# A change to a kernel

A Trainium2 kernel in raw Bass. Each change is traced through the code before it is run; then its result is given, and at the end why.

## The inputs

From the reference program:

~~~python
kernel_name = 'mk_decoder_preln_d1_seqx_r4_de9f5f'
~~~

The reference program's inputs, by name, type and shape:

~~~text
x: float32 [16, 128, 256]
ctx_512: float32 [16, 128, 128]
L0_attn_Wq: float32 [8, 16, 256, 64]
L0_attn_bq: float32 [8, 16, 64]
L0_attn_Wk: float32 [8, 16, 256, 64]
L0_attn_bk: float32 [8, 16, 64]
L0_attn_Wv: float32 [8, 16, 256, 64]
L0_attn_bv: float32 [8, 16, 64]
L0_attn_Wo: float32 [8, 1024, 256]
L0_attn_bo: float32 [8, 256]
L0_attn_ln1_s: float32 [8, 256]
L0_attn_ln1_b: float32 [8, 256]
L0_attn_W1: float32 [8, 256, 1024]
L0_attn_b1: float32 [8, 1024]
L0_attn_W2: float32 [8, 1024, 256]
L0_attn_b2: float32 [8, 256]
L0_attn_ln2_s: float32 [8, 256]
L0_attn_ln2_b: float32 [8, 256]
L0_xattn_Wq: float32 [256, 256]
L0_xattn_bq: float32 [256]
L0_xattn_Wk: float32 [128, 256]
L0_xattn_bk: float32 [256]
L0_xattn_Wv: float32 [128, 256]
L0_xattn_bv: float32 [256]
L0_xattn_Wo: float32 [256, 256]
L0_xattn_bo: float32 [256]
L0_ffn_gate_w: float32 [8, 256]
L0_ffn_shared_gate: float32 [512, 256]
L0_ffn_shared_up: float32 [512, 256]
L0_ffn_shared_down: float32 [256, 512]
L0_ffn_r_gate: float32 [8, 512, 256]
L0_ffn_r_up: float32 [8, 512, 256]
L0_ffn_r_down: float32 [8, 256, 512]
~~~

## The kernel

This version passes the check below. Parts that the changes do not touch are left out, as marked.

~~~python
from contextlib import ExitStack
import concourse.bass as bass
from concourse import mybir
F32 = mybir.dt.float32
F32R = mybir.dt.float32r
U32 = mybir.dt.uint32
I32 = mybir.dt.int32
ALU = mybir.AluOpType
ACT = mybir.ActivationFunctionType
AX = mybir.AxisListType
P = 128
SEQS, SEQ, D = 16, 128, 256
KD = D // P
LAYERS, HEADS, HK, F = 8, 16, 64, 1024
HC = F // P
TS = 4
TOK = TS * SEQ
TILES = SEQS // TS
# ... lines 19 to 33 left out
PAIRS = HC // 2
def attention_stack(nc, X, ident, x, Wkvq, bkvq, Wo, bo, s1, c1, W1, b1, W2, b2, s2, c2):
    with ExitStack() as ctx:
        def sb(name, shape, dt=F32):
            return ctx.enter_context(nc.sbuf_tensor(name, shape, dt))
        def sem(name):
            return ctx.enter_context(nc.semaphore(name))
# ... lines 41 to 70 left out
        MV = sb("MV", [P, 2, TS, 2])
        RSTD = sb("RSTD", [P, 2, TS])
# ... lines 73 to 84 left out
        x_in = [sem(f"x_in{k}") for k in range(2)]
        staged = [sem(f"staged{s}") for s in range(RING)]
        ba_in = [sem(f"ba_in{h}") for h in range(2)]
        bo_in, b1_in, b2_in, wo_in, w2_in, ln1_in, ln2_in = (
            sem(n) for n in ("bo_in", "b1_in", "b2_in", "wo_in", "w2_in", "ln1_in", "ln2_in"))
        k_mm, v_mm, q_mm, y_mm, x1t_mm, h_mm, z_mm, xt_mm = (
            sem(n) for n in ("k_mm", "v_mm", "q_mm", "y_mm", "x1t_mm", "h_mm", "z_mm", "xt_mm"))
        b_neg, clipped, ex, log, inv, y_act, x1_hi, h_act, z_act, xt_hi = (
            sem(n) for n in ("b_neg", "clipped", "ex", "log", "inv", "y_act", "x1_hi", "h_act", "z_act", "xt_hi"))
        snap, kf, wq, kv_mul, sums, stat, denom, residue, recip, xt_lo, x1_lo = (
            sem(n) for n in ("snap", "kf", "wq", "kv_mul", "sums", "stat", "denom", "residue", "recip", "xt_lo", "x1_lo"))
        y_b, res1, mv1, x0, n1, z_b, res2, mv2, n2, mv0 = (
            sem(n) for n in ("y_b", "res1", "mv1", "x0", "n1", "z_b", "res2", "mv2", "n2", "mv0"))
        half_set, w_hi, w_lo, r1, r2, xn_s, xn, r0 = (
            sem(n) for n in ("half_set", "w_hi", "w_lo", "r1", "r2", "xn_s", "xn", "r0"))
        att, att_s, x1, x1_s = (sem(n) for n in ("att", "att_s", "x1", "x1_s"))
# ... lines 101 to 107 left out
        block = ctx.enter_context(nc.Block())
        @block.sync
        def _(sp):
# ... lines 111 to 121 left out
            def load_ln(dst, scale, bias, layer, done):
                sp.dma_start(dst[:, 0, :], scale[bass.ds(layer, 1), :].to_broadcast([P, D])).then_inc(done, 16)
                sp.dma_start(dst[:, 1, :], bias[bass.ds(layer, 1), :].to_broadcast([P, D])).then_inc(done, 16)
            def load_row(dst, b, layer, done):
                sp.dma_start(dst[:, :], b[bass.ds(layer, 1), :].to_broadcast([P, D])).then_inc(done, 16)
# ... lines 127 to 178 left out
        def _(pool):
            def split_piece(layer, k, first):
# ... lines 181 to 193 left out
                nc.gpsimd.tensor_tensor(hi, src, ONE[:, :].to_broadcast(src.shape), ALU.mult).then_inc(w_hi, 1)
                pool.wait_ge(w_hi, layer * PIECES + (k + 1))
                nc.gpsimd.tensor_tensor(lo, src, hi.bitcast(F32), ALU.subtract).then_inc(w_lo, 1)
            def rstd(out, var, eps, var_sem, var_value, done, value):
                pool.wait_ge(var_sem, var_value)
                nc.gpsimd.tensor_tensor(out, var, eps[:, 0:out.shape[1]], ALU.add).then_inc(done, 1)
# ... lines 200 to 206 left out
            def normed_input(l, t):
# ... lines 208 to 213 left out
                nc.gpsimd.tensor_tensor(r, r, bcast(LN2P[:, 0, :], TS), ALU.mult).then_inc(xn_s, 1)
                pool.wait_ge(xn_s, g + 1)
                nc.gpsimd.tensor_tensor(X[:, t * TS:(t + 1) * TS, :], r, bcast(LN2P[:, 1, :], TS),
                                        ALU.add).then_inc(xn, 1)
            def slot(l, t, load=False):
# ... lines 219 to 230 left out
                if tile:
# ... lines 232 to 236 left out
                    nc.gpsimd.tensor_tensor(r, r, bcast(LN1P[:, 0, :], TS), ALU.mult).then_inc(x1_s, 1)
                    pool.wait_ge(x1_s, g + 1)
                    nc.gpsimd.tensor_tensor(r, r, bcast(LN1P[:, 1, :], TS), ALU.add).then_inc(x1, 1)
# ... lines 240 to 242 left out
            for k in range(HC):
                if k == 0 or k == 2:
                    for t in range(TILES)[:1] if k == 0 else range(1, TILES):
                        bs = slice(t * TS, (t + 1) * TS)
# ... lines 247 to 260 left out
        def _(pe):
# ... lines 262 to 324 left out
            def slot(l, t):
# ... lines 326 to 336 left out
                if tile:
# ... lines 338 to 341 left out
                    pe.wait_ge(att, g * PAIRS + 3)
                    down(WO, ATT, (0, 2), range(HC - 2))
                    pe.wait_ge(att, g * PAIRS + 4)
# ... lines 345 to 396 left out
        def _(act):
# ... lines 398 to 518 left out
        def _(dve):
            def by_seq(ap):
                return ap.rearrange("p c (b s) -> p (c b) s", b=TS)
            def features(l, t, p):
                n, b = (l * TILES + t) * PAIRS + p, p % 2
                dve.wait_ge(ex, n + 1)
                nc.vector.tensor_scalar(EX[:, b, 2:4, :], EX[:, b, 2:4, :], -1.0, 1.0, ALU.add, ALU.add).then_inc(snap, 1)
# ... lines 526 to 528 left out
                for i in range(2):
                    c = 2 * p + i
                    nc.vector.scalar_tensor_tensor(EX[:, b, 2 + i, :], PS[:, KB + i, :], BUP[:, 0, c:c + 1],
                                                   EX[:, b, 2 + i, :], ALU.add, ALU.max).then_inc(kf, 1)
                nc.vector.tensor_scalar(EX[:, b, 4:6, :], EX[:, b, 4:6, :], -1.0, 1.0, ALU.add, ALU.add).then_inc(snap, 1)
                dve.wait_ge(snap, 2 * n + 2)
                for i in range(2):
                    c = 2 * p + i
                    nc.vector.scalar_tensor_tensor(EX[:, b, 4 + i, :], PS[:, QB + i, :], BUP[:, 2, c:c + 1],
                                                   EX[:, b, 4 + i, :], ALU.add, ALU.max).then_inc(wq, 1)
            def sums_of(l, t, p, normed1=None, biased2=None):
                n, b = (l * TILES + t) * PAIRS + p, p % 2
                for i in range(2):
# ... lines 542 to 544 left out
                    nc.vector.scalar_tensor_tensor(EX[:, b, i, :], PS[:, VB + i, :], BA[:, 1, c:c + 1],
                                                   EX[:, b, 2 + i, :], ALU.add, ALU.mult).then_inc(kv_mul, 1)
# ... lines 547 to 551 left out
                nc.vector.tensor_reduce(SUMS[:, b, :], by_seq(EX[:, b, 0:4, :]), AX.X, ALU.add).then_inc(sums, 1)
            def denominators(l, t, p):
# ... lines 554 to 556 left out
                nc.vector.tensor_scalar(sumk, sumk, TINY, 1.0 / EPS_ATT, ALU.max, ALU.mult).then_inc(stat, 1)
# ... lines 558 to 562 left out
                nc.vector.tensor_tensor(q, q, spread(ES[:, b, :], SEQ), ALU.add).then_inc(denom, 1)
                if at_least(l, t, 1) or p > 1:
                    dve.wait_ge(att, n - 1)
                nc.vector.scalar_tensor_tensor(CC[:, b, :], kvs, 1.0 / EPS_ATT, ES[:, b, :], ALU.mult,
                                               ALU.mult).then_inc(stat, 1)
                dve.wait_ge(stat, n * 4 + 3)
                nc.vector.tensor_tensor(CE[:, b, :], CC[:, b, :], ES[:, b, :], ALU.mult).then_inc(stat, 1)
            def newton(l, t, p, between=None):
                n, b = (l * TILES + t) * PAIRS + p, p % 2
                dve.wait_ge(inv, n + 1)
                nc.vector.tensor_tensor(EX[:, b, 4:6, :], EX[:, b, 4:6, :], INV[:, b, :, :], ALU.mult).then_inc(residue, 1)
# ... lines 574 to 576 left out
                nc.vector.scalar_tensor_tensor(INV[:, b, :, :], EX[:, b, 4:6, :], 2.0, INV[:, b, :, :], ALU.subtract,
                                               ALU.mult).then_inc(recip, 1)
            def input_lo(j):
                dve.wait_ge(xt_hi, j + 1)
                nc.vector.tensor_tensor(XTLO[:, :, :], PS[:, KB:KB + 2, :], XTHI[:, :, :].bitcast(F32),
                                        ALU.subtract).then_inc(xt_lo, 1)
            def hidden_lo(g):
                dve.wait_ge(x1_hi, g + 1)
                nc.vector.tensor_tensor(X1LO[:, :, :], PS[:, KB:KB + 2, :], X1HI[:, :, :].bitcast(F32),
                                        ALU.subtract).then_inc(x1_lo, 1)
            def biased(mm, value, bias, bias_in, layer, t, free, done):
# ... lines 588 to 592 left out
                nc.vector.tensor_tensor(T[:, :, :], Ytm[:, :, :], bcast(bias[:, :], TS), ALU.add).then_inc(done, 1)
            def residual(w, value, gelu, add, res):
                dve.wait_ge(gelu, value)
                nc.vector.tensor_tensor(R[:, w, :, :], T[:, :, :], add, ALU.add).then_inc(res, 1)
# ... lines 597 to 664 left out
            def norm_input(t):
                dve.wait_ge(r0, 2 * t + 2)
# ... lines 667 to 671 left out
            def input_statistics(t):
                if t < 2:
                    dve.wait_ge(x_in[t], 16 if t == 0 else 16 * (TILES - 1))
                for b in range(t * TS, (t + 1) * TS):
                    ins = nc.vector.bn_stats(ST0[:, b, :], X[:, b, :])
# ... lines 677 to 687 left out
            for p in range(PAIRS):
# ... lines 689 to 693 left out
                if p < TILES - 1:
                    norm_input(p + 1)
                if p == 0:
                    newton(0, 0, p)
            input_lo(1)
            slot(0, 0)
            slot(0, 1)
            with dve.Fori(0, LAYERS - 1, 1) as l:
                for t in range(2, TILES + 2):
# ... lines 703 to 708 stand in the diff
E, FF = 8, 512
FC = FF // P
RT = SEQS + E - 1
ROWS = RT * P
class FeedForward:
    def __init__(self, nc, ctx):
        def sb(name, shape):
            return ctx.enter_context(nc.sbuf_tensor(name, shape, F32))
        self.WGU = sb("WGU", [P, E, 2, KD, FF])
        self.WD = sb("WD", [P, E, FC, D])
# ... lines 719 to 729 stand in the diff
            return ctx.enter_context(nc.sbuf_tensor(name, shape, dt))
        def sem(name):
            return ctx.enter_context(nc.semaphore(name))
        XIN = sb("XIN", [P, SEQS, D])
        CTXS = sb("CTXS", [P, SEQS, CTX])
        WQ = sb("XWQ", [P, KD, D])
        WK = sb("XWK", [P, D])
        WV = sb("XWV", [P, D])
        WOX = sb("XWO", [P, KD, D])
# ... lines 739 to 745 left out
        MV = sb("XMV", [P, SEQS, 2])
        RSTD = sb("XRSTD", [P, SEQS])
# ... lines 748 to 756 left out
        E = sb("XE", [P, 2, CH, SEQ])
# ... lines 758 to 765 left out
        PARTS = (slice(0, TS), slice(TS, SEQS))
        x_in = [sem(f"xx_in{k}") for k in range(2)]
        w_in, bias_in = (sem(n) for n in ("xw_in", "xbias_in"))
        set0, ones_set, v0, r0, mask_set, kx = (sem(n) for n in ("xset0", "xones_set", "xv0", "xr0", "xmask_set", "xkx"))
        prep, z, mx, sh, rd, o, v1, ob, upd = (
            sem(n) for n in ("xprep", "xz", "xmx", "xsh", "xrd", "xo", "xv1", "xob", "xupd"))
        zct_mm, qk_mm, v_mm, s_mm, pt_mm, pv_mm, ot_mm, p_mm = (
            sem(n) for n in ("xzct_mm", "xqk_mm", "xv_mm", "xs_mm", "xpt_mm", "xpv_mm", "xot_mm", "xp_mm"))
        zct, qt, kt, e, et, ot = (sem(n) for n in ("xzct", "xqt", "xkt", "xe", "xet", "xot"))
        block = ctx.enter_context(nc.Block())
        @block.sync
        def _(sp):
            def load_inputs(k):
                bs = PARTS[k]
                sp.dma_start(XIN[:, bs, :], x[bs, :, :].rearrange("b s d -> s b d")).then_inc(x_in[k], 16)
                sp.dma_start(CTXS[:, bs, :], ctx_in[bs, :, :].rearrange("b s d -> s b d")).then_inc(x_in[k], 16)
            load_inputs(0)
            sp.dma_start(WQ[:, :, :], Wq.rearrange("(c p) n -> p c n", p=P)).then_inc(w_in, 16)
            sp.dma_start(WK[:, :], Wk).then_inc(w_in, 16)
            sp.dma_start(WV[:, :], Wv).then_inc(w_in, 16)
            sp.dma_start(WOX[:, :, :], Wo.rearrange("(c p) n -> p c n", p=P)).then_inc(w_in, 16)
            load_inputs(1)
            sp.dma_start(BQ[:, :], bq.rearrange("(c p) -> p c", p=P), allow_slow_non_contiguous=True).then_inc(bias_in, 16)
            sp.dma_start(BK[:, :], bk.rearrange("(c p) -> p c", p=P), allow_slow_non_contiguous=True).then_inc(bias_in, 16)
            sp.dma_start(BV[:, :], bv.unsqueeze(0).to_broadcast([P, D])).then_inc(bias_in, 16)
            sp.dma_start(BOX[:, :], bo.unsqueeze(0).to_broadcast([P, D])).then_inc(bias_in, 16)
            def rows(w):
                return w.rearrange("(c p) n -> p c n", p=P)
            sp.dma_start(ffn.GT[:, :, :], rows(a["L0_ffn_gate_w"]), allow_slow_non_contiguous=True
                         ).then_inc(ffn.shared_in, 16)
            for m, n in enumerate(("gate", "up")):
                sp.dma_start(ffn.SGU[:, m, :, :], rows(a["L0_ffn_shared_" + n])).then_inc(ffn.shared_in, 16)
            sp.dma_start(ffn.SD[:, :, :], rows(a["L0_ffn_shared_down"])).then_inc(ffn.shared_in, 16)
            sp.wait_ge(ffn.zero_set, 1)
            sp.dma_start(ffn.rows_in[:, :].rearrange("(u p) d -> p u d", p=P), bcast(ffn.ZERO[:, :], RT)
                         ).then_inc(ffn.zeroed, 16)
            for e in range(a["L0_ffn_r_gate"].shape[0]):
                for m, n in enumerate(("gate", "up")):
                    sp.dma_start(ffn.WGU[:, e, m, :, :], rows(a["L0_ffn_r_" + n][e, :, :])).then_inc(ffn.routed_in, 16)
# ... lines 805 to 815 stand in the diff
            nc.gpsimd.affine_select(out=MASK[:, :, :], in_=MASK[:, :, :], compare_op=ALU.is_ge, fill=0.0, base=XK - 1,
                                    pattern=[[XK, CH], [0, SEQ]], channel_multiplier=-1).then_inc(mask_set, 1)
            def rstd(k):
                bs = PARTS[k]
                pool.wait_ge(prep, 3 * k + 3)
                nc.gpsimd.tensor_scalar(RSTD[:, bs], MV[:, bs, 1], 1e-5, None, ALU.add).then_inc(v0, 1)
                pool.wait_ge(v0, k + 1)
                nc.gpsimd.tensor_tensor(RSTD[:, bs], RSTD[:, bs], HALF[:, bs], ALU.pow).then_inc(r0, 1)
            rstd(0)
            pool.wait_ge(mask_set, 2)
            def apart(i, j, c):
                u = (2 * i + j) * KD + c
                pool.wait_ge(kt, 2 * i + (j + 1))
                if not (type(i) is int and u < 2):
                    pool.wait_ge(s_mm, u - 1)
                nc.gpsimd.tensor_tensor(KX[:, c, :, :], bcast(KT[:, j, c, :], CH), MASK[:, :, :], ALU.mult).then_inc(kx, 1)
            apart(0, 0, 0)
            apart(0, 0, 1)
            rstd(1)
            apart(0, 1, 0)
            apart(0, 1, 1)
            with pool.Fori(1, SEQS // 2, 1) as i:
                for j in range(2):
                    for c in range(KD):
                        apart(i, j, c)
# ... lines 841 to 853 left out
        def _(pe):
            def turn_inputs(b, j):
# ... lines 856 to 860 left out
                nc.tensor.transpose(A[:, 2 * P:3 * P], CSEQ[:, j, :], ident[:, :]).then_inc(zct_mm, 1)
# ... lines 862 to 915 left out
            def run(i, j):
# ... lines 917 to 934 left out
                if before:
                    pe.wait_ge(upd, b)
# ... lines 937 to 948 left out
        def _(act):
            def inputs(b, j):
                act.wait_ge(zct_mm, b + 1)
                nc.scalar.copy(ZT[:, j, :, :], A[:, 0:2 * P].rearrange("p (c t) -> p c t", c=KD))
                nc.scalar.copy(CT[:, j, :], A[:, 2 * P:3 * P]).then_inc(zct, 1)
            def qk(b, j):
                act.wait_ge(qk_mm, b + 1)
                for c in range(KD):
                    ins = nc.scalar.activation(KT[:, j, c, :], A[:, (2 + c) * P:(3 + c) * P], ACT.Identity,
                                               bias=BK[:, c:c + 1])
                ins.then_inc(kt, 1)
                for c in range(KD):
                    ins = nc.scalar.activation(QT[:, j, c, :], A[:, c * P:(c + 1) * P], ACT.Identity, bias=BQ[:, c:c + 1])
                ins.then_inc(qt, 1)
            def weights(b, c):
                act.wait_ge(sh, b * KD + (c + 1))
                nc.scalar.activation(E[:, c, :, :], E[:, c, :, :], ACT.Exp, scale=XK ** -0.5).then_inc(e, 1)
            def turned_weights(b, c):
                act.wait_ge(pt_mm, b * KD + (c + 1))
                nc.scalar.copy(ET[:, c, :, :], PT[:, :].rearrange("p (h s) -> p h s", h=CH)).then_inc(et, 1)
            def turned_output(b, j):
                act.wait_ge(ot_mm, b + 1)
                nc.scalar.copy(OT[:, j, :, :], B[:, 256:512].rearrange("p (c t) -> p c t", c=KD)).then_inc(ot, 1)
            def run(i, j):
                b, before, after, after2 = step(i, j)
                k = 1 - j
                turned_weights(b, 0)
                if after:
                    qk(b + 1, k)
                weights(b, 1)
                turned_weights(b, 1)
                if before:
                    turned_output(b - 1, k)
                if after:
                    weights(b + 1, 0)
                if after2:
                    inputs(b + 2, j)
            act.wait_ge(bias_in, 64)
            inputs(0, 0)
            qk(0, 0)
            inputs(1, 1)
            weights(0, 0)
            steps(act, run)
            turned_output(SEQS - 1, 1)
        @block.vector
        def _(dve):
            def normed(b, j):
# ... lines 996 to 998 left out
                nc.vector.tensor_scalar(Z[:, j, :], X[:, b, :], MV[:, b, 0:1], RSTD[:, bass.ds(b, 1)], ALU.subtract,
                                        ALU.mult).then_inc(z, 1)
            def values(b, j):
                dve.wait_ge(v_mm, b + 1)
                nc.vector.tensor_tensor(V1[:, j, :, 0:XK], A[:, 0:D].rearrange("p (h k) -> p h k", h=XH),
                                        BV[:, :].rearrange("p (h k) -> p h k", h=XH), ALU.add).then_inc(v1, 1)
            def shifted(b, c):
# ... lines 1006 to 1008 left out
                nc.vector.tensor_reduce(MX[:, c, :], scores, AX.X, ALU.max).then_inc(mx, 1)
                dve.wait_ge(mx, u + 1)
                nc.vector.tensor_tensor(E[:, c, :, :], scores, spread(MX[:, c, :], SEQ), ALU.subtract).then_inc(sh, 1)
            def output(b, j, c):
# ... lines 1013 to 1017 left out
                nc.vector.tensor_tensor(O[:, j, c * P:(c + 1) * P].rearrange("p (h k) -> p h k", h=CH),
                                        out[:, :, 0:XK], spread(RD[:, c, :], XK), ALU.mult).then_inc(o, 1)
            def update(b):
                dve.wait_ge(p_mm, b + 1)
                dve.wait_ge(ob, b + 1)
                nc.vector.tensor_tensor(X[:, b, :], X[:, b, :], B[:, 256:512], ALU.add).then_inc(upd, 1)
            def run(i, j):
                b, before, after, after2 = step(i, j)
                k = 1 - j
                nc.vector.tensor_tensor(X[:, b, :], X[:, b, :], BOX[:, :], ALU.add).then_inc(ob, 1)
# ... lines 1028 to 1038 left out
            def prepare(k):
                bs = PARTS[k]
                dve.wait_ge(x_in[k], 32)
                nc.vector.tensor_tensor(X[:, bs, :], X[:, bs, :], XIN[:, bs, :], ALU.add).then_inc(prep, 1)
                dve.wait_ge(prep, 3 * k + 1)
                for b in range(bs.start, bs.stop):
                    ins = nc.vector.bn_stats(ST[:, b, :], X[:, b, :])
                ins.then_inc(prep, 1)
                dve.wait_ge(prep, 3 * k + 2)
                for b in range(bs.start, bs.stop):
                    ins = nc.vector.bn_aggr(MV[:, b, :], ST[:, b, :])
                ins.then_inc(prep, 1)
            prepare(0)
            dve.wait_ge(r0, 1)
# ... lines 1053 to 1056 left out
            dve.wait_ge(bias_in, 64)
            values(0, 0)
            shifted(0, 0)
            dve.wait_ge(r0, 2)
            dve.wait_ge(prep, 6)
            steps(dve, run)
            update(SEQS - 1)
def mixture(nc, X, ident, out, ffn):
    with ExitStack() as ctx:
# ... lines 1066 to 1081 stand in the diff
        ST = sb("RST", [P, SEQS, 6])
        MV = sb("RMV", [P, SEQS, 2])
        RSTD = sb("RRSTD", [P, SEQS])
        HALF = sb("RHALF", [P, SEQS])
        BEFORE = sb("BEFORE", [P, P])
        ONES = sb("RONES", [P, P])
        IOTE = sb("IOTE", [P, SEQS, E])
        IOT128 = sb("IOT128", [P, E, SEQS])
        IOTU = sb("IOTU", [P, RT, E])
        LG = sb("LG", [P, SEQS, E])
        MXL = sb("MXL", [P, SEQS])
        SC = sb("SC", [P, SEQS])
        PICK = sb("PICK", [P, SEQS, E])
        IDX = sb("IDX", [P, SEQS])
        OH = sb("OH", [P, SEQS, E])
        TOTS = sb("TOTS", [P, SEQS, E])
        BASE = sb("BASE", [P, SEQS + 1, E])
        MORE = sb("MORE", [P, E, SEQS])
        NT = sb("NT", [P, E])
        START = sb("START", [P, E + 1])
        PAST = sb("PAST", [P, RT, E])
        EIDF = sb("EIDF", [P, RT])
        RB = sb("RB", [P, E])
# ... lines 1105 to 1118 stand in the diff
            nc.gpsimd.memset(ONES[:, :], 1.0)
            nc.gpsimd.memset(BASE[:, 0, :], 0.0)
            nc.gpsimd.memset(START[:, 0:1], 0.0)
            nc.gpsimd.iota(IOTE[:, :, :], pattern=[[0, SEQS], [1, E]], base=0, channel_multiplier=0,
                           allow_small_or_imprecise_dtypes=True)
            nc.gpsimd.iota(IOT128[:, :, :], pattern=[[0, E], [P, SEQS]], base=0, channel_multiplier=0,
                           allow_small_or_imprecise_dtypes=True)
            nc.gpsimd.iota(IOTU[:, :, :], pattern=[[1, RT], [0, E]], base=0, channel_multiplier=0,
                           allow_small_or_imprecise_dtypes=True)
            nc.gpsimd.memset(BEFORE[:, :], 1.0).then_inc(consts, 1)
            pool.wait_ge(consts, 1)
            nc.gpsimd.affine_select(out=BEFORE[:, :], in_=BEFORE[:, :], compare_op=ALU.is_ge, fill=0.0, base=-1,
                                    pattern=[[1, P]], channel_multiplier=-1).then_inc(before_set, 1)
            pool.wait_ge(prep, 2)
# ... lines 1133 to 1144 stand in the diff
                pool.indirect_dma_start(out=ffn.rows_in[:, :], out_offset=bass.IndirectOffsetOnAxis(ROW[:, b:b + 1], 0),
                                        in_=ZN[:, b, :], in_offset=None).then_inc(scattered, 16)
            pool.wait_ge(scattered, 16 * SEQS)
        @block.tensor
        def _(pe):
            def turn_rows(q):
                pe.wait_ge(zn, q + 1)
                if q >= 2:
                    pe.wait_ge(zg, q - 1)
                for kc in range(KD):
                    for b in range(TS):
                        ins = nc.tensor.transpose(PSX[:, 2 + 2 * (q % 2) + kc, b * P:(b + 1) * P],
                                                  ZN[:, q * TS + b, kc * P:(kc + 1) * P], ident[:, :])
                ins.then_inc(zt_mm, 1)
            def logits(q):
                pe.wait_ge(zg, q + 1)
                for b in range(TS):
                    s = q * TS + b
                    for kc in range(KD):
                        ins = nc.tensor.matmul(PSX[:, 6, s * E:(s + 1) * E], ZG[:, q, kc, b * P:(b + 1) * P],
                                               GT[:, kc, :], start=(kc == 0), stop=(kc == KD - 1))
                return ins
            def gate_up(q, c):
                n = q * FC + c
                for m, (done, read) in enumerate(((g_mm, sg), (u_mm, hs))):
                    if n >= 2:
                        pe.wait_ge(read, n - 1)
                    for kc in range(KD):
                        ins = nc.tensor.matmul(PSX[:, 2 + 2 * (c % 2) + m, :], SGU[:, m, kc, c * P:(c + 1) * P],
                                               ZG[:, q, kc, :], start=(kc == 0), stop=(kc == KD - 1))
                    ins.then_inc(done, 1)
            def counts():
                pe.wait_ge(before_set, 1)
# ... lines 1178 to 1180 left out
                nc.tensor.matmul(PSX[:, 7, P:2 * P], ONES[:, :], ohs, start=True, stop=True).then_inc(pre_mm, 1)
            def down(q):
                pe.wait_ge(hs, (q + 1) * FC)
                if q > 0:
                    pe.wait_ge(upd, q)
# ... lines 1186 to 1191 left out
            pe.wait_ge(ffn.shared_in, 64)
# ... lines 1193 to 1209 left out
        @block.scalar
        def _(act):
            for q in range(TILES):
                act.wait_ge(zt_mm, q + 1)
                nc.scalar.copy(ZG[:, q, :, :], PSX[:, 2 + 2 * (q % 2):4 + 2 * (q % 2), :]).then_inc(zg, 1)
            act.wait_ge(mxl, 1)
            nc.scalar.activation(SC[:, :], MXL[:, :], ACT.Sigmoid).then_inc(sc, 1)
            for n in range(TILES * FC):
                c = n % FC
                act.wait_ge(g_mm, n + 1)
                if n >= 2:
                    act.wait_ge(hs, n - 1)
                nc.scalar.activation(SGS[:, c % 2, :], PSX[:, 2 + 2 * (c % 2), :], ACT.Silu).then_inc(sg, 1)
        @block.vector
        def _(dve):
            for b in range(SEQS):
                ins = nc.vector.bn_stats(ST[:, b, :], X[:, b, :])
            ins.then_inc(prep, 1)
            dve.wait_ge(prep, 1)
            for b in range(SEQS):
                ins = nc.vector.bn_aggr(MV[:, b, :], ST[:, b, :])
            ins.then_inc(prep, 1)
            dve.wait_ge(r0, 1)
# ... lines 1233 to 1239 stand in the diff
            def then(ins):
                steps[0] += 1
                ins.then_inc(step, 1)
                dve.wait_ge(step, steps[0])
            dve.wait_ge(consts, 1)
            dve.wait_ge(lg_mm, 1)
            then(nc.vector.tensor_copy(LG[:, :, :], PSX[:, 6, 0:P].rearrange("p (b e) -> p b e", e=E)))
            nc.vector.tensor_reduce(MXL[:, :], LG[:, :, :], AX.X, ALU.max).then_inc(mxl, 1)
            dve.wait_ge(mxl, 1)
            then(nc.vector.tensor_tensor(PICK[:, :, :], LG[:, :, :], spread(MXL[:, :], E), ALU.is_lt))
            then(nc.vector.scalar_tensor_tensor(PICK[:, :, :], PICK[:, :, :], float(E), IOTE[:, :, :], ALU.mult, ALU.add))
            then(nc.vector.tensor_reduce(IDX[:, :], PICK[:, :, :], AX.X, ALU.min))
            nc.vector.tensor_tensor(OH[:, :, :], IOTE[:, :, :], spread(IDX[:, :], E), ALU.is_equal).then_inc(oh, 1)
            dve.wait_ge(pre_mm, 1)
            then(nc.vector.tensor_copy(TOTS[:, :, :], PSX[:, 7, P:2 * P].rearrange("p (b e) -> p b e", e=E)))
            for b in range(SEQS):
                then(nc.vector.tensor_tensor(BASE[:, b + 1, :], BASE[:, b, :], TOTS[:, b, :], ALU.add))
            then(nc.vector.tensor_tensor(MORE[:, :, :], spread(BASE[:, SEQS, :], SEQS), IOT128[:, :, :], ALU.is_gt))
            then(nc.vector.tensor_reduce(NT[:, :], MORE[:, :, :], AX.X, ALU.add))
            for e in range(E):
                then(nc.vector.tensor_tensor(START[:, e + 1:e + 2], START[:, e:e + 1], NT[:, e:e + 1], ALU.add))
            then(nc.vector.tensor_tensor(PAST[:, :, :], bcast(START[:, 1:E + 1], RT), IOTU[:, :, :], ALU.is_le))
            then(nc.vector.tensor_reduce(EIDF[:, :], PAST[:, :, :], AX.X, ALU.add))
            then(nc.vector.tensor_scalar(EID[:, :], EIDF[:, :], float(E - 1), None, ALU.min))
            then(nc.vector.tensor_scalar(RB[:, :], START[:, 0:E], float(P), None, ALU.mult))
            then(nc.vector.tensor_tensor(POS[:, :, :], BASE[:, 0:SEQS, :], bcast(RB[:, :], SEQS), ALU.add))
            then(nc.vector.tensor_tensor(POS[:, :, :], POS[:, :, :], PSX[:, 7, 0:P].rearrange("p (b e) -> p b e", e=E),
                                         ALU.add))
            dve.wait_ge(oh, 1)
            then(nc.vector.tensor_tensor(POS[:, :, :], POS[:, :, :], OH[:, :, :], ALU.mult))
            then(nc.vector.tensor_reduce(POSF[:, :], POS[:, :, :], AX.X, ALU.add))
            nc.vector.tensor_copy(ROW[:, :], POSF[:, :]).then_inc(row, 1)
            def gated(q, c):
# ... lines 1273 to 1277 left out
                nc.vector.tensor_tensor(HS[:, c, :], SGS[:, c % 2, :], PSX[:, 3 + 2 * (c % 2), :],
                                        ALU.mult).then_inc(hs, 1)
            def added(q):
                dve.wait_ge(o_mm, q + 1)
                for b in range(2):
                    x2 = X[:, q * TS + 2 * b:q * TS + 2 * b + 2, :]
                    ins = nc.vector.tensor_tensor(x2, x2, PSX[:, b, :].rearrange("p (s d) -> p s d", s=2), ALU.add)
                ins.then_inc(upd, 1)
            for q in range(TILES):
                for c in range(FC):
                    gated(q, c)
# ... lines 1289 to 1295 stand in the diff
        def sem(name):
            return ctx.enter_context(nc.semaphore(name))
        WGU, WD = ffn.WGU, ffn.WD
        XU = sb("XU", [P, 2, D])
        XTU = sb("XTU", [P, 2, KD, P])
        SG = sb("SG", [P, 2, FF])
# ... lines 1302 to 1307 stand in the diff
        xt, sg, ac, at, ou = (sem(n) for n in ("uxt", "sg", "ac", "at", "ou"))
        PAIRS = RT // 2
        block = ctx.enter_context(nc.Block())
        @block.sync
        def _(sp):
            def load(i, j):
# ... lines 1314 to 1336 stand in the diff
        def _(pe):
            def turn_input(i, j):
                u = 2 * i + j
                pe.wait_ge(xu_in[j], 16 * i + 16)
                if not (type(i) is int and u == 0):
                    pe.wait_ge(xt, u)
                for kc in range(KD):
                    ins = nc.tensor.transpose(PSX[:, 6, kc * P:(kc + 1) * P], XU[:, j, kc * P:(kc + 1) * P], ident[:, :])
                ins.then_inc(xt_mm, 1)
            def gate_up(i, j):
                u = 2 * i + j
                e = nc.tensor.value_load(EID[0:1, bass.ds(u, 1)], min_val=0, max_val=E - 1)
                pe.wait_ge(xt, u + 1)
                for m, done in enumerate((g_mm, u_mm)):
                    if not (type(i) is int and i == 0):
                        pe.wait_ge((sg, ac)[m], u - 1)
                    for kc in range(KD):
                        ins = nc.tensor.matmul(PSX[:, 2 * m + j, :], XTU[:, j, kc, :], WGU[:, e, m, kc, :],
                                               start=(kc == 0), stop=(kc == KD - 1))
                    ins.then_inc(done, 1)
            def turn_hidden(i, j):
# ... lines 1358 to 1361 left out
                for c in range(FC):
                    ins = nc.tensor.transpose(PSX[:, 4, c * P:(c + 1) * P], AC[:, j, c * P:(c + 1) * P], ident[:, :])
# ... lines 1364 to 1384 left out
            pe.wait_ge(ffn.routed_in, 16 * 3 * E)
# ... lines 1386 to 1395 left out
        def _(act):
            def evac_input(i, j):
                act.wait_ge(xt_mm, 2 * i + (j + 1))
                nc.scalar.copy(XTU[:, j, :, :], PSX[:, 6, 0:D].rearrange("p (c t) -> p c t", c=KD)).then_inc(xt, 1)
            def silu(i, j):
                u = 2 * i + j
                act.wait_ge(g_mm, u + 1)
                nc.scalar.activation(SG[:, j, :], PSX[:, j, :], ACT.Silu).then_inc(sg, 1)
            def evac_hidden(i, j):
                act.wait_ge(at_mm, 2 * i + (j + 1))
                nc.scalar.copy(AT[:, j, :, :], PSX[:, 4, :].rearrange("p (c t) -> p c t", c=FC)).then_inc(at, 1)
            def pair(i, more):
                evac_hidden(i, 0)
                silu(i, 1)
                evac_input(i + 1, 0)
                evac_hidden(i, 1)
                silu(i + 1, 0)
                if more:
                    evac_input(i + 1, 1)
            evac_input(0, 0)
            evac_input(0, 1)
            silu(0, 0)
            with act.Fori(0, PAIRS - 1, 1) as i:
                pair(i, True)
            pair(PAIRS - 1, False)
            evac_hidden(PAIRS, 0)
        @block.vector
        def _(dve):
            def product(i, j):
                u = 2 * i + j
                dve.wait_ge(sg, u + 1)
                dve.wait_ge(u_mm, u + 1)
                nc.vector.tensor_tensor(AC[:, j, :], SG[:, j, :], PSX[:, 2 + j, :], ALU.mult).then_inc(ac, 1)
            def result(i, j, first):
                u = 2 * i + j
                dve.wait_ge(o_mm, u + 1)
                if not first:
                    dve.wait_ge(stored[j], 16 * i)
                nc.vector.tensor_copy(OU[:, j, :], PSX[:, 5 + 2 * j, 0:D]).then_inc(ou, 1)
            def pair(i, first):
                product(i, 1)
                result(i, 0, first)
                product(i + 1, 0)
                result(i, 1, first)
            product(0, 0)
            pair(0, True)
# ... lines 1442 to 1474 stand in the diff
        ident = ctx.enter_context(nc.sbuf_tensor("ident", [P, P], F32))
        ident_set = ctx.enter_context(nc.semaphore("ident_set"))
        with nc.Block() as block:
            @block.gpsimd
            def _(pool):
                nc.gpsimd.memset(ident[:, :], 0.0).then_inc(ident_set, 1)
                pool.wait_ge(ident_set, 1)
                nc.gpsimd.affine_select(out=ident[:, :], in_=ident[:, :], compare_op=ALU.not_equal, fill=1.0, base=0,
                                        pattern=[[-1, P]], channel_multiplier=1).then_inc(ident_set, 1)
                pool.wait_ge(ident_set, 2)
        attention_stack(nc, X, ident, a["x"], *(a["L0_attn_" + n] for n in (
            "Wkvq", "bkvq", "Wo", "bo", "ln1_s", "ln1_b", "W1", "b1", "W2", "b2", "ln2_s", "ln2_b")))
        with ExitStack() as late:
            ffn = FeedForward(nc, late)
            cross_attention(nc, X, ident, ffn, a, a["x"], a["ctx_512"], *(a["L0_xattn_" + n] for n in (
                "Wq", "bq", "Wk", "bk", "Wv", "bv", "Wo", "bo")))
            mixture(nc, X, ident, out, ffn)
# ... lines 1492 to 1521 left out
~~~

## The check

Each version is built for the chip and then run in the instruction-level simulator with its race detector on. The run must end, and the outputs must be finite and agree with the reference within bounds. A version can fail by a data race, a semaphore race, a deadlock, NaN or inf, wrong values, a read of memory that it has not written, or a refusal by the build. The simulator fills memory that was never written with NaN and refuses most reads of bytes that still belong to an earlier tile.

## Change 1, to the kernel above

~~~diff
--- before.py
+++ after.py
@@ -703,6 +703,7 @@
                     slot(l, t)
             for t in range(2, TILES + 2):
                 slot(LAYERS - 1, t)
+ROW_W = D + 16
 XH, XK = 16, 16
 CH = P // XK
 CTX = 128
@@ -719,11 +720,10 @@
         self.SGU = sb("SGU", [P, 2, KD, FF])
         self.SD = sb("SD", [P, FC, D])
         self.GT = sb("GT", [P, KD, E])
-        self.ZERO = sb("ZERO", [P, D])
-        self.rows_in = nc.dram_tensor("rows_in", (ROWS, D), F32, kind="Internal").ap()
-        self.rows_out = nc.dram_tensor("rows_out", (ROWS, D), F32, kind="Internal").ap()
-        self.shared_in, self.routed_in, self.zero_set, self.zeroed = (
-            ctx.enter_context(nc.semaphore(n)) for n in ("shared_in", "routed_in", "zero_set", "zeroed"))
+        self.ZERO = sb("ZERO", [P, ROW_W])
+        self.rows_in = nc.dram_tensor("rows_in", (ROWS, ROW_W), F32, kind="Internal").ap()
+        self.shared_in, self.routed_in, self.zero_set, self.zeroed, self.shared_out = (
+            ctx.enter_context(nc.semaphore(n)) for n in ("shared_in", "routed_in", "zero_set", "zeroed", "shared_out"))
 def cross_attention(nc, X, ident, ffn, a, x, ctx_in, Wq, bq, Wk, bk, Wv, bv, Wo, bo):
     with ExitStack() as ctx:
         def sb(name, shape, dt=F32):
@@ -805,11 +805,14 @@
                 sp.dma_start(ffn.WD[:, e, :, :], rows(a["L0_ffn_r_down"][e, :, :])).then_inc(ffn.routed_in, 16)
         @block.gpsimd
         def _(pool):
-            nc.gpsimd.memset(ffn.ZERO[:, :], 0.0).then_inc(ffn.zero_set, 1)
+            nc.gpsimd.memset(ffn.ZERO[:, :], 0.0).then_inc(set0, 1)
+            pool.wait_ge(set0, 1)
+            nc.gpsimd.iota(ffn.ZERO[:, D:D + 1].bitcast(I32), pattern=[[0, 1]], base=SEQS * P, channel_multiplier=0
+                           ).then_inc(ffn.zero_set, 1)
             nc.gpsimd.memset(HALF[:, :], -0.5).then_inc(set0, 1)
             nc.gpsimd.memset(MASK[:, :, :], 1.0).then_inc(set0, 1)
             nc.gpsimd.memset(V1[:, :, :, XK:XK + 1], 1.0).then_inc(ones_set, 1)
-            pool.wait_ge(set0, 2)
+            pool.wait_ge(set0, 3)
             nc.gpsimd.affine_select(out=MASK[:, :, :], in_=MASK[:, :, :], compare_op=ALU.is_ge, fill=0.0, base=0,
                                     pattern=[[-XK, CH], [0, SEQ]], channel_multiplier=1).then_inc(mask_set, 1)
             pool.wait_ge(mask_set, 1)
@@ -1066,16 +1069,15 @@
         EID = ctx.enter_context(nc.sbuf_tensor("EID", [P, RT], I32))
         ROW = ctx.enter_context(nc.sbuf_tensor("ROW", [P, SEQS], U32))
         PSX = ctx.enter_context(nc.psum_tensor("PSX", [P, 8, 512], F32))
-        route(nc, X, ident, ffn, EID, ROW, PSX)
-        experts(nc, ident, ffn, EID, PSX)
-        combine(nc, X, ffn.rows_out, ROW, out)
-def route(nc, X, ident, ffn, EID, ROW, PSX):
+        route(nc, X, ident, ffn, EID, ROW, PSX, out)
+        experts(nc, ident, ffn, EID, PSX, out)
+def route(nc, X, ident, ffn, EID, ROW, PSX, out):
     with ExitStack() as ctx:
         def sb(name, shape, dt=F32):
             return ctx.enter_context(nc.sbuf_tensor(name, shape, dt))
         def sem(name):
             return ctx.enter_context(nc.semaphore(name))
-        ZN = sb("ZN", [P, SEQS, D])
+        ZN = sb("ZN", [P, SEQS, ROW_W])
         ZG = sb("ZG", [P, TILES, KD, TOK])
         SGS = sb("SGS", [P, 2, TOK])
         HS = sb("HS", [P, FC, TOK])
@@ -1105,14 +1107,20 @@
         POS = sb("POS", [P, SEQS, E])
         POSF = sb("POSF", [P, SEQS])
         SGU, SD, GT = ffn.SGU, ffn.SD, ffn.GT
-        consts, before_set, v0, r0, xs, scattered = (
-            sem(n) for n in ("rconsts", "before_set", "rv0", "rr0", "rxs", "scattered"))
+        consts, before_set, v0, r0, xs, scattered, token = (
+            sem(n) for n in ("rconsts", "before_set", "rv0", "rr0", "rxs", "scattered", "rtoken"))
         zt_mm, lg_mm, pre_mm, g_mm, u_mm, o_mm = (
             sem(n) for n in ("rzt_mm", "lg_mm", "pre_mm", "rg_mm", "ru_mm", "ro_mm"))
         zg, sc, sg = (sem(n) for n in ("zg", "sc", "rsg"))
         prep, zn, step, oh, row, mxl, hs, upd = (
             sem(n) for n in ("rprep", "rzn", "rstep", "roh", "rrow", "rmxl", "rhs", "rupd"))
         block = ctx.enter_context(nc.Block())
+        @block.sync
+        def _(sp):
+            for q in range(TILES):
+                sp.wait_ge(upd, q + 1)
+                sp.dma_start(out[q * TS:(q + 1) * TS, :, :].rearrange("b s d -> s b d"), X[:, q * TS:(q + 1) * TS, :]
+                             ).then_inc(ffn.shared_out, 16)
         @block.gpsimd
         def _(pool):
             nc.gpsimd.memset(HALF[:, :], -0.5)
@@ -1133,12 +1141,15 @@
             nc.gpsimd.tensor_scalar(RSTD[:, :], MV[:, :, 1], 1e-5, None, ALU.add).then_inc(v0, 1)
             pool.wait_ge(v0, 1)
             nc.gpsimd.tensor_tensor(RSTD[:, :], RSTD[:, :], HALF[:, :], ALU.pow).then_inc(r0, 1)
+            nc.gpsimd.iota(ZN[:, :, D:ROW_W].bitcast(I32), pattern=[[P, SEQS], [0, ROW_W - D]], base=0, channel_multiplier=1
+                           ).then_inc(token, 1)
             pool.wait_ge(sc, 1)
             pool.wait_ge(zt_mm, TILES)
             for b in range(SEQS):
-                ins = nc.gpsimd.tensor_tensor(ZN[:, b, :], ZN[:, b, :], SC[:, b:b + 1].to_broadcast([P, D]), ALU.mult)
+                ins = nc.gpsimd.tensor_tensor(ZN[:, b, 0:D], ZN[:, b, 0:D], SC[:, b:b + 1].to_broadcast([P, D]), ALU.mult)
             ins.then_inc(xs, 1)
             pool.wait_ge(xs, 1)
+            pool.wait_ge(token, 1)
             pool.wait_ge(row, 1)
             pool.wait_ge(ffn.zeroed, 16)
             for b in range(SEQS):
@@ -1233,7 +1244,7 @@
             dve.wait_ge(prep, 2)
             for q in range(TILES):
                 for b in range(q * TS, (q + 1) * TS):
-                    ins = nc.vector.tensor_scalar(ZN[:, b, :], X[:, b, :], MV[:, b, 0:1], RSTD[:, b:b + 1], ALU.subtract,
+                    ins = nc.vector.tensor_scalar(ZN[:, b, 0:D], X[:, b, :], MV[:, b, 0:1], RSTD[:, b:b + 1], ALU.subtract,
                                                   ALU.mult)
                 ins.then_inc(zn, 1)
             steps = [0]
@@ -1289,7 +1300,7 @@
                     if c == 0 and q > 0:
                         added(q - 1)
             added(TILES - 1)
-def experts(nc, ident, ffn, EID, PSX):
+def experts(nc, ident, ffn, EID, PSX, out):
     with ExitStack() as ctx:
         def sb(name, shape, dt=F32):
             return ctx.enter_context(nc.sbuf_tensor(name, shape, dt))
@@ -1302,6 +1313,8 @@
         AC = sb("AC", [P, 2, FF])
         AT = sb("AT", [P, 2, FC, P])
         OU = sb("OU", [P, 2, D])
+        TOKEN = sb("TOKEN", [P, RT])
+        token_in = sem("token_in")
         xu_in = [sem(f"xu_in{j}") for j in range(2)]
         stored = [sem(f"stored{j}") for j in range(2)]
         xt_mm, g_mm, u_mm, at_mm, o_mm = (sem(n) for n in ("uxt_mm", "g_mm", "u_mm", "at_mm", "o_mm"))
@@ -1314,23 +1327,25 @@
                 u = 2 * i + j
                 if not (type(i) is int and i == 0):
                     sp.wait_ge(xt_mm, u - 1)
-                sp.dma_start(XU[:, j, :], ffn.rows_in[bass.ds(u * P, P), :]).then_inc(xu_in[j], 16)
+                sp.dma_start(XU[:, j, :], ffn.rows_in[bass.ds(u * P, P), 0:D]).then_inc(xu_in[j], 16)
             for j in range(2):
                 load(0, j)
+            sp.dma_start(TOKEN[:, :], ffn.rows_in[:, D].rearrange("(u p) -> p u", p=P), allow_slow_non_contiguous=True
+                         ).then_inc(token_in, 16)
             with sp.Fori(1, PAIRS, 1) as i:
                 for j in range(2):
                     load(i, j)
             load(PAIRS, 0)
         @block.gpsimd
         def _(pool):
-            def store(i, j):
-                u = 2 * i + j
+            tokens = out.rearrange("b s d -> (b s) d")
+            pool.wait_ge(token_in, 16)
+            pool.wait_ge(ffn.shared_out, 16 * TILES)
+            for u in range(RT):
                 pool.wait_ge(ou, u + 1)
-                pool.dma_start(ffn.rows_out[bass.ds(u * P, P), :], OU[:, j, :]).then_inc(stored[j], 16)
-            with pool.Fori(0, PAIRS, 1) as i:
-                for j in range(2):
-                    store(i, j)
-            store(PAIRS, 0)
+                pool.indirect_dma_start(out=tokens, out_offset=bass.IndirectOffsetOnAxis(TOKEN[:, u:u + 1].bitcast(U32), 0),
+                                        in_=OU[:, u % 2, :], in_offset=None, bounds_check=SEQS * P - 1, oob_is_err=False,
+                                        compute_op=ALU.add).then_inc(stored[u % 2], 16)
             pool.wait_ge(stored[0], 16 * (PAIRS + 1))
             pool.wait_ge(stored[1], 16 * PAIRS)
         @block.tensor
@@ -1442,33 +1457,6 @@
             with dve.Fori(1, PAIRS, 1) as i:
                 pair(i, False)
             result(PAIRS, 0, False)
-def combine(nc, X, rows_out, ROW, out):
-    with ExitStack() as ctx:
-        def sem(name):
-            return ctx.enter_context(nc.semaphore(name))
-        RO = ctx.enter_context(nc.sbuf_tensor("RO", [P, SEQS, D], F32))
-        ro_in = [sem(f"ro_in{h}") for h in range(2)]
-        ready, written = sem("ready"), sem("written")
-        block = ctx.enter_context(nc.Block())
-        @block.sync
-        def _(sp):
-            for t in range(TILES):
-                sp.wait_ge(ready, t + 1)
-                sp.dma_start(out[t * TS:(t + 1) * TS, :, :].rearrange("b s d -> s b d"),
-                             X[:, t * TS:(t + 1) * TS, :]).then_inc(written, 16)
-            sp.wait_ge(written, 16 * TILES)
-        @block.gpsimd
-        def _(pool):
-            for b in range(SEQS):
-                pool.indirect_dma_start(out=RO[:, b, :], out_offset=None, in_=rows_out[:, :],
-                                        in_offset=bass.IndirectOffsetOnAxis(ROW[:, b:b + 1], 0)
-                                        ).then_inc(ro_in[b // (SEQS // 2)], 16)
-        @block.vector
-        def _(dve):
-            for t in range(TILES):
-                bs = slice(t * TS, (t + 1) * TS)
-                dve.wait_ge(ro_in[t // 2], 16 * SEQS // 2)
-                nc.vector.tensor_tensor(X[:, bs, :], X[:, bs, :], RO[:, bs, :], ALU.add).then_inc(ready, 1)
 def decoder(nc, a, out):
     with ExitStack() as ctx:
         X = ctx.enter_context(nc.sbuf_tensor("X", [P, SEQS, D], F32))
~~~

### Trace

1. The hunks, in order.
- H1: adds `ROW_W = D + 16` = 272.
- H2: `ZERO` becomes [128, 272] and `rows_in` (2944, 272), with RT = 23. `rows_out` is removed; semaphore `shared_out` is new.
- H3: Pool memsets `ZERO` (`set0`), waits, writes an iota of 2048 into `ZERO[:, D:D + 1]` as I32 (`zero_set`). The later wait on `set0` goes from 2 to 3.
- H4: `out` is passed to `route` and `experts`; the `combine` call goes; `ZN` becomes [128, 16, 272].
- H5: semaphore `token`; a new SP program in `route` stores `X` to `out` after `upd`, incrementing `shared_out`.
- H6: iota into `ZN[:, :, D:ROW_W]` (`token`); scaling limited to `0:D`; wait on `token` before the scatter.
- H7: the DVE normalisation writes `ZN[:, b, 0:D]`.
- H8, H9: `experts` takes `out`; `TOKEN` [128, 23] F32 and `token_in` are new.
- H10: `XU` loads read columns `0:D`; `TOKEN` is loaded from `rows_in[:, D]`; stores become 23 indirect scatter-adds into `out` on `stored[u % 2]`.
- H11: `combine` is deleted, with `ro_in`, `ready`, `written`.

2. `set0`. All increments come from Pool: the `ZERO` memset gives 1, `HALF` 2, `MASK` 3. Could another increment meet `pool.wait_ge(set0, 1)`? The other two memsets stand after that wait in Pool's stream, so only the first can meet it. The wait for 3 needs all three. The iota rewrites a column of the memset behind that wait. SP's `sp.wait_ge(ffn.zero_set, 1)` now follows the iota, which follows the completed memset, so the fill of `rows_in` reads 272 written columns: 0.0, except column 256, which holds integer 2048.

3. `ZN` tail. The iota has pattern `[[P, SEQS], [0, 16]]` and channel multiplier 1, so partition p of sequence b holds 128b + p: 0 at (b 0, p 0), 1029 at (8, 5), 2047 at (15, 127). `tokens = out.rearrange("b s d -> (b s) d")` puts token (b, s) at row 128b + s, and s is the partition of `X`, so the values match. DVE writes, PE transposes (`kc * P:(kc + 1) * P`, up to 256) and the Pool multiplies touch only `0:D`, disjoint from 256:272. The scatter reads all 272 columns after `xs`, `token`, `row` and `ffn.zeroed`. Source and destination rows are both 272 wide, 1088 bytes. Iota and indirect DMA belong to GpSimd and both operands are in SBUF or DRAM.

4. Stores in `route`. `added(q)` writes `X[:, 4q:4q + 4, :]` in two instructions and increments `upd` on the second. q = 0 waits for 1, q = 3 waits for 4, and `added` runs four times (q − 1 for q = 1, 2, 3, then `added(TILES - 1)`). This is the same form as the deleted `ready` wait. Nothing printed writes those rows of `X` afterwards. `shared_out` ends at 64, and the only wait is `pool.wait_ge(ffn.shared_out, 16 * TILES)` = 64, the full count, so no partial value is relied on. These DMAs may still be in flight when the `route` block ends. Do they read freed memory? They read `X`, allocated in `decoder`, and `shared_out` lives in `ffn`; both outlive `route`. The wait stands before the first scatter-add, which orders the plain writes of `out` before the accumulates.

5. `TOKEN` load. `rows_in[:, D]` viewed `(u p) -> p u` gives `TOKEN[p, u]` = row 128u + p, the same row that `XU[p, j]` gets for tile u. It is 2944 single-element runs, 184 per engine over 16 engines, far below the descriptor limit. The copy is F32 to F32 with no cast, so SP may issue it, and the bits are moved unchanged; small integers read as subnormals, not NaN. Its source is complete by `pool.wait_ge(scattered, 16 * SEQS)` at the end of `route`, which also covers the `XU` loads. `token_in` has one DMA and one wait at 16.

6. Scatter-add loop by hand. u = 0 waits `ou` ≥ 1, reads `OU[:, 0]`, and `stored[0]` reaches 16. u = 1 waits `ou` ≥ 2, reads `OU[:, 1]`, and `stored[1]` reaches 16. u = 2 waits `ou` ≥ 3, which comes from `result(1, 0, False)` after `dve.wait_ge(stored[0], 16)`, so scatter 0 has completed. u = 11 follows `stored[1]` ≥ 80. u = 22 follows `result(11, 0, False)` and `stored[0]` ≥ 176. Totals are 12 × 16 = 192 = `16 * (PAIRS + 1)` and 11 × 16 = 176 = `16 * PAIRS`, with PAIRS = 11. Each semaphore has one DMA in flight at a time, so the waits are unambiguous. The new waits on `token_in` and `shared_out` depend on nothing in `experts`' compute, so no cycle forms.

7. Indices. Each token has one `ROW`, so each of 0 to 2047 appears once among the 2944 rows; the other 896 hold 2048, above `bounds_check=SEQS * P - 1`, and `oob_is_err=False` drops them. The Trainium skill, "DMA: Bandwidth & Descriptors", requires unique destination indices within one scatter; the in-range ones are unique, and the repeated 2048 writes nothing. The sum is `X` plus the shared expert plus the routed row, as `combine` formed it. Accumulation is issued from GpSimd, where it is allowed. Padding rows have zero input and give finite `OU`.

8. Are neighbouring scatter-adds ordered? Scatter u is ordered after u − 2 through `stored[u % 2]`. Between u − 1 and u stands only `pool.wait_ge(ou, u + 1)`. For u = 1, `result(0, 1, True)` waits on no `stored` at all. For u = 2 the chain holds `stored[0]` only, so scatter 1 may still be running. The same skill page states that two DMAs on one queue are not ordered, and that an accumulating DMA beside another access of the same bytes must wait for the earlier semaphore. Both DMAs name `out=tokens`, the whole of `out`, as a read-modify-write destination. By step 7 the rows actually reached are disjoint, since a token lies in one tile only.

9. Does a shared nominal destination count as a race? The Trainium skill does not say how the detector sizes an indirect write. The printed lines give one fact: the 16 scatters in `route` all name `ffn.rows_in[:, :]`, increment `scattered` with no wait between them, and reach disjoint rows in a passing version. Plain indirect writes are therefore judged by rows reached or exempt. The accumulating form adds a read of the same disjoint rows, and skipped rows touch no bytes. No byte is shared, so no race follows from the printed lines.

10. Removed waits and space. `ro_in`, `ready` and `written` go with `combine`. Completion of `out` is now held by `shared_out` ≥ 64 and the two final `stored` waits on Pool. `ZN` grows 1024 bytes per partition, `ZERO` 64, `TOKEN` 92; the total cannot be formed, as several allocations are left out, and the expert weights alone take 96 KiB.

11. Weighing. No fault is certain. The possible ones, in order met: a build refusal for space or for the bitcast index operand, neither shown by a printed line; then a reported race between scatter-adds u − 1 and u. The riskiest new access is that accumulate into `out`. It is closed against the plain stores by `pool.wait_ge(ffn.shared_out, 16 * TILES)` and against its neighbours by the uniqueness of the token ids. The version is expected to pass.

Verdict before the run: it passes the check (chance of passing: 66 in 100).

### Result

The version passed the check. It also gave the right result on a Trainium2 chip.

## Why change 1 passed

A near version read memory that it had not written, or went out of bounds:

~~~text
RuntimeError: Attempt to read data for sbuf tensor ZN (id: 85) accessed memory that's potentially conflicting with
  - XIN (line 730, 
~~~

From that version to this one:

~~~diff
--- before.py
+++ after.py
@@ -1142,5 +1142,6 @@
             pool.wait_ge(v0, 1)
             nc.gpsimd.tensor_tensor(RSTD[:, :], RSTD[:, :], HALF[:, :], ALU.pow).then_inc(r0, 1)
-            nc.gpsimd.iota(ZN[:, :, D].bitcast(I32), pattern=[[P, SEQS]], base=0, channel_multiplier=1).then_inc(token, 1)
+            nc.gpsimd.iota(ZN[:, :, D:ROW_W].bitcast(I32), pattern=[[P, SEQS], [0, ROW_W - D]], base=0, channel_multiplier=1
+                           ).then_inc(token, 1)
             pool.wait_ge(sc, 1)
             pool.wait_ge(zt_mm, TILES)
~~~

The change widens `ZN` to `ROW_W` = 272 columns, while the scatter in `route` keeps `in_=ZN[:, b, :]` and so reads every column of a row. The DVE normalisation and the Pool multiply write only `ZN[:, b, 0:D]`. Columns 256 to 271 have one writer: the iota into `ZN[:, :, D:ROW_W]` with pattern `[[P, SEQS], [0, ROW_W - D]]`, which repeats the token id 16 times. `pool.wait_ge(token, 1)` orders it before the scatter.

The near version wrote `ZN[:, :, D]` alone, leaving columns 257 to 271 unwritten: 15 columns, 60 bytes per sequence in each partition. The message says that a read of `ZN` met memory conflicting with `XIN`, a tensor of `cross_attention` whose space was released earlier. The part shown does not name the instruction; it is likely the scatter, the one printed read of those columns.

The deciding rule comes from the check and the message: for most reads, bytes read under a name must first be written under that name. In the kernel before the change `ZN` had `D` columns and the DVE write covered them all. Downstream only `0:D` and column `D` of `rows_in` are loaded, so the stale padding would likely not reach `out` on a chip (not run).

The trace in hindsight. The forecast was right. Step 3 decided it: the iota fills 256:272 and the scatter reads all 272 columns after `token`. Step 11 ranked the accumulate into `out` as riskiest, not this read.

Step 10 is right in "the expert weights alone take 96 KiB": `WGU` is 8 × 2 × 2 × 512 × 4 bytes = 64 KiB and `WD` 8 × 4 × 256 × 4 = 32 KiB, so the sum of 96 KiB stands.

Step 9 inferred the detector's treatment of indirect writes from the passing scatters, a guess. The result settles it, along with space and the bitcast index. Step 10's total rested on left-out allocations.

To carry over. When an SBUF tensor is widened to carry extra columns and an unchanged DMA still reads whole rows, list the writer of every column, padding included, before that read.
